# A change to a kernel

A Trainium2 kernel in Tile for eight cores. Each change is traced through the code before it is run; then its result is given, and at the end why.

## The inputs

From the reference program:

~~~python
kernel_name = 'mk_recurrent_d2_jaxref_r8_4d415b'
~~~

The reference program's inputs, by name, type and shape, before any split over the cores:

~~~text
L0_attn_x: bfloat16 [4, 512, 128]
L0_attn_global_token: bfloat16 [1, 1, 128]
L0_attn_qkv_w: bfloat16 [384, 128]
L0_attn_proj_w: bfloat16 [128, 128]
L0_attn_proj_b: bfloat16 [128]
L0_ffn_router_weight: bfloat16 [8, 128]
L0_ffn_router_bias: bfloat16 [8]
L0_ffn_gate_up_proj: bfloat16 [8, 128, 512]
L0_ffn_gate_up_bias: bfloat16 [8, 512]
L0_ffn_down_proj: bfloat16 [8, 256, 128]
L0_ffn_down_bias: bfloat16 [8, 128]
L1_attn_w_qkv: bfloat16 [3072, 128]
L1_attn_w_out: bfloat16 [128, 1024]
L1_attn_rel_bias: bfloat16 [255, 16]
L1_ffn_router_W: bfloat16 [128, 15]
L1_ffn_router_b: bfloat16 [15]
L1_ffn_sW1: bfloat16 [128, 128]
L1_ffn_sb1: bfloat16 [128]
L1_ffn_sW2: bfloat16 [128, 128]
L1_ffn_sb2: bfloat16 [128]
L1_ffn_eW1: bfloat16 [15, 128, 128]
L1_ffn_eb1: bfloat16 [15, 128]
L1_ffn_eW2: bfloat16 [15, 128, 128]
L1_ffn_eb2: bfloat16 [15, 128]
~~~

## The kernel

This version passes the check below.

~~~python
import numpy as np
import ml_dtypes
from concourse import bass, mybir
F32 = mybir.dt.float32
F16 = mybir.dt.float16
BF16 = mybir.dt.bfloat16
AF = mybir.ActivationFunctionType
ALU = mybir.AluOpType
AX = mybir.AxisListType
MASK = -30000.0
DLO, DHI, NOK = 1e-30, 1e30, 128 * 32
GROUPS = [list(range(8))]
SILU7 = float(7.0 * 1.702 / (1.0 + np.exp(-7.0 * 1.702)))
def input_shard_spec():
    return {"L0_attn_x": (("core_a", "core_b"), None, None)}
def _consts():
    c = {}
    c["i16"] = np.eye(128, dtype=np.float16)
    j = np.zeros((128, 128), np.float16)
    for r in range(64):
        j[r, 63 - r] = 1.0
        j[64 + r, 64 + 63 - r] = 1.0
    bm = np.zeros((128, 16), np.float16)
    for r in range(128):
        bm[r, r // 8] = 1.0
    ksel = np.zeros((128, 128), np.float16)
    for h in range(4):
        for r in range(7):
            ksel[r, 32 * h + 8 + r] = 1.0
    selm = np.zeros((128, 4, 128), np.float16)
    bmpad = np.zeros((128, 4, 16), np.float16)
    for g in range(4):
        for jj in range(4):
            selm[4 * g + jj, g, 32 * jj + 14] = 1.0
            bmpad[32 * jj : 32 * jj + 8, g, 4 * g + jj] = 1.0
            bmpad[32 * jj + 14, g, 4 * g + jj] = 1.0
    c["pk"] = np.concatenate([bm, bmpad.reshape(128, 64), selm.reshape(128, 512), j], axis=1)
    bv = np.zeros((16, 16, 32), np.float16)
    for h in range(16):
        bv[h, h, 0:9] = 1.0
    c["bv"] = bv.reshape(16, 512)
    kaq = np.zeros((2, 8, 770), np.float16)
    ka, qb = kaq[:, :, 0:513], kaq[:, :, 513:770]
    sel = np.zeros((2, 128, 64), np.float32)
    for par in range(2):
        if par == 0:
            for r in range(4):
                ka[par, r, 128 * r + 64 : 128 * r + 128] = MASK
        ka[par, 4, 0] = MASK
        ka[par, 5, 128:512] = MASK
        ka[par, 6, :] = 1.0
        grp = np.zeros(257, int) - 1
        grp[1:256] = np.arange(1, 256) // 64
        for r in range(4):
            qb[par, r] = (grp == r).astype(np.float16)
        c0 = np.zeros(257)
        c0[0] = c0[256] = 1
        qb[par, 4] = 1.0 if par == 1 else 1.0 - c0
        qb[par, 5] = c0 if par == 1 else 0.0
        for u in range(64):
            sel[par, 64 * par + u, u] = 1.0
    kaq = np.einsum("rm,prn->pmn", ksel[0:8].astype(np.float32), kaq.astype(np.float32)).astype(np.float16)
    c["kaq"] = kaq
    c["sel"] = sel.astype(ml_dtypes.bfloat16)
    return c
def kernel(tc, ins, outs):
    nc = tc.nc
    out = outs[0]
    C = {k: nc.inline_tensor(v, name="kc_" + k) for k, v in _consts().items()}
    import contextlib
    ctx = contextlib.ExitStack()
    with ctx:
        W = ctx.enter_context(tc.tile_pool(name="w", bufs=1))
        A = ctx.enter_context(tc.tile_pool(name="a", bufs=1))
        gub = W.tile([128, 8, 256], BF16, name="gub")
        nc.gpsimd.memset(gub[:], 0.0)
        pid = nc.partition_id()
        par = pid % 2
        bat = pid // 2
        T = ctx.enter_context(tc.tile_pool(name="t", bufs=3))
        c0x = contextlib.ExitStack()
        PB0 = c0x.enter_context(tc.tile_pool(name="pb0", bufs=2, space=bass.MemoryType.PSUM))
        PM0 = c0x.enter_context(tc.tile_pool(name="pm0", bufs=4, space=bass.MemoryType.PSUM))
        psum = [PB0, PM0]
        def pbig(dt=F32):
            return psum[0].tile([128, 1024], dt, name="big", tag="big")
        def pmm(shape=(128, 512), dt=F32):
            return psum[1].tile(list(shape), dt, name="mm", tag="mm")
        def th(a):
            return a.tensor if hasattr(a, "tensor") else a
        mm = nc.tensor.matmul
        V = nc.vector
        mhalf = W.tile([128, 4], F32, name="mhalf")
        V.memset(mhalf[:], -0.5)
        ones16 = W.tile([128, 256], F16, name="ones16")
        V.memset(ones16[:], 1.0)
        dummy = W.tile([128, 1], F32, name="dummy")
        nc.scalar.activation(dummy[:], mhalf[:, 0:1], AF.Exp)
        warm = pbig()
        for _ in range(20):
            mm(warm[:, 0:256], lhsT=ones16[:, 0:128], rhs=ones16[:], start=True, stop=True)
        x = ins["L0_attn_x"]
        xn_t = A.tile([128, 4, 128], BF16, name="x_nat")
        nc.sync.dma_start(out=xn_t[1:128, :, :], in_=bass.AP(th(x), 0, [[128, 127], [128 * 128, 4], [1, 128]]))
        nc.scalar.dma_start(out=xn_t[0:1, 1:4, :], in_=bass.AP(th(x), 127 * 128, [[128, 1], [128 * 128, 3], [1, 128]]))
        nc.scalar.dma_start(out=xn_t[0:1, 0, :], in_=x[0, 511:512, :])
        def load(name, shape, src, eng=nc.sync, dt=BF16):
            t = W.tile(shape, dt, name=name)
            eng.dma_start(out=t[:], in_=src)
            return t
        i16 = load("i16", [128, 128], C["i16"][:, :], nc.sync, F16)
        wqkv0 = load("wqkv0", [128, 3, 128], ins["L0_attn_qkv_w"].rearrange("(w o) c -> o w c", w=3))
        kaq = load("kaq", [128, 770], C["kaq"][bass.ds(par, 1), :, :].rearrange("a p u -> (a p) u"), nc.gpsimd, F16)
        ka = kaq[:, 0:513]
        qb = kaq[:, 513:770]
        gT = load("gT", [128, 1], ins["L0_attn_global_token"].rearrange("a b c -> c (a b)"), nc.scalar)
        rw0 = load("rw0", [8, 128], ins["L0_ffn_router_weight"][:, :], nc.scalar)
        pk = load("pk", [128, 720], C["pk"][:, :], nc.sync, F16)
        bm128 = pk[:, 0:16]
        bmpad = pk[:, 16:80].rearrange("p (g m) -> p g m", g=4)
        selm = pk[:, 80:592].rearrange("p (g m) -> p g m", g=4)
        j16 = pk[:, 592:720]
        sel = load("sel", [128, 64], C["sel"][bass.ds(par, 1), :, :].rearrange("a p u -> (a p) u"), nc.gpsimd)
        gup = W.tile([128, 8, 512], BF16, name="gup")
        gsrc = ins["L0_ffn_gate_up_proj"].rearrange("e h n -> h e n")
        nc.sync.dma_start(out=gup[:, 0:4, 256:512], in_=gsrc[:, 0:4, 256:512])
        gbt = th(ins["L0_ffn_gate_up_bias"])
        rb0 = load("rb0", [128, 8], bass.AP(th(ins["L0_ffn_router_bias"]), 0, [[0, 128], [1, 8]]))
        gbu = load("gbu", [16, 128], bass.AP(gbt, 256, [[512, 8], [128, 2], [1, 128]]))
        nc.sync.dma_start(out=gup[:, 4:8, 256:512], in_=gsrc[:, 4:8, 256:512])
        nc.sync.dma_start(out=gub[0:1, :, :], in_=bass.AP(gbt, 0, [[4096, 1], [512, 8], [1, 256]]))
        bv = load("bv", [16, 16, 32], C["bv"].rearrange("p (g m) -> p g m", g=16), nc.sync, F16)
        pw0 = load("pw0", [128, 128], ins["L0_attn_proj_w"][:, :])
        rbias = load("rbias", [128, 2, 16], bass.AP(th(ins["L1_attn_rel_bias"]), 0, [[16, 128], [127 * 16, 2], [1, 16]]))
        w1s = ins["L1_attn_w_qkv"].rearrange("(d w h) c -> d w h c", w=3, h=16)
        w1 = load("w1qk", [64, 2, 16, 128], w1s[:, 0:2, :, :])
        w1v = load("w1v", [64, 16, 128], w1s[:, 2, :, :])
        wo1 = load("wo1", [128, 1024], ins["L1_attn_w_out"][:, :])
        nc.sync.dma_start(out=gup[:, 0:4, 0:256], in_=gsrc[:, 0:4, 0:256])
        nc.sync.dma_start(out=gup[:, 4:8, 0:256], in_=gsrc[:, 4:8, 0:256])
        dwn = W.tile([128, 8, 2, 128], BF16, name="dwn")
        dsrc = ins["L0_ffn_down_proj"].rearrange("e (i p) h -> p e i h", p=128)
        for q in range(2):
            nc.sync.dma_start(out=dwn[:, 4 * q : 4 * q + 4, :, :], in_=dsrc[:, 4 * q : 4 * q + 4, :, :])
        dwb = load("dwb", [8, 128], ins["L0_ffn_down_bias"][:, :])
        pb0 = load("pb0", [128, 128], bass.AP(th(ins["L0_attn_proj_b"]), 0, [[0, 128], [1, 128]]))
        wpad = W.tile([128, 2, 16, 32], BF16, name="wpad")
        V.memset(wpad[:], 0.0)
        ibf = W.tile([128, 128], BF16, name="ibf")
        V.tensor_copy(ibf[:], i16[:])
        zer = W.tile([128, 256], F16, name="zer")
        nc.gpsimd.memset(zer[:], 0.0)
        i32 = W.tile([128, 128], F32, name="i32")
        V.tensor_copy(i32[:], i16[:])
        def lnorm(src, k, dst, nm, split=True):
            st = T.tile([128, k, 6], F32, name=nm + "st")
            mv = T.tile([128, k, 2], F32, name=nm + "mv")
            ve = T.tile([128, k], F32, name=nm + "ve")
            rs = T.tile([128, k], F32, name=nm + "rs")
            for i in range(k):
                V.bn_stats(st[:, i, :], src[:, i, :])
                V.bn_aggr(mv[:, i, :], st[:, i, :])
            V.tensor_scalar(ve[:], mv[:, :, 1], 1e-5, None, ALU.add)
            pw = nc.gpsimd.tensor_tensor(rs[:], ve[:], mhalf[:, 0:k], ALU.pow)
            if split:
                nb = T.tile([128, k], F32, name=nm + "nb")
                V.scalar_tensor_tensor(nb[:], mv[:, :, 0], -1.0, rs[:], ALU.mult, ALU.mult)
            for i in range(k):
                if i % 2 == 0 or not split:
                    V.tensor_scalar(dst[:, i, :], src[:, i, :], mv[:, i, 0:1], rs[:, i : i + 1], ALU.subtract, ALU.mult)
                else:
                    nc.scalar.activation(dst[:, i, :], src[:, i, :], AF.Identity, scale=rs[:, i : i + 1], bias=nb[:, i : i + 1])
            return pw.ins
        E = mybir.EngineType
        ctx.enter_context(tc.manual_schedule(engines={E.PE}))
        wp = pmm((128, 1024), BF16)
        for w in range(3):
            nc.tensor.transpose(wp[:, 128 * w : 128 * w + 128], wqkv0[:, w, :], ibf[:])
        wvk = W.tile([128, 2, 128], BF16, name="wvk")
        nc.scalar.copy(wpad[:, :, :, 0:8], wp[:, 0:256].rearrange("p (w h d) -> p w h d", w=2, h=16))
        nc.scalar.copy(wvk[:].rearrange("p a b -> p (a b)"), wp[:, 128:384])
        for _ in range(7):
            mm(warm[:, 0:256], lhsT=ones16[:, 0:128], rhs=ones16[:], start=True, stop=True)
        rwp = pmm((128, 8), BF16)
        nc.tensor.transpose(rwp[:], rw0[:], ibf[0:8, 0:8])
        rw0t = W.tile([128, 8], F32, name="rw0t")
        nc.scalar.copy(rw0t[:], rwp[:])
        kgp = pmm((128, 1))
        mm(kgp[:], lhsT=wvk[:, 0, :], rhs=gT[:], start=True, stop=True)
        xn32 = A.tile([128, 4, 128], F32, name="xn32")
        xT = A.tile([128, 512], F16, name="xT")
        xo32 = A.tile([128, 256], F32, name="xo32")
        xo16 = A.tile([128, 257], F16, name="xo16")
        kgbd = T.tile([128, 16], F16, name="kgbd")
        u0 = T.tile([128, 16], F16, name="u0")
        dveman = contextlib.ExitStack()
        dveman.enter_context(tc.manual_schedule(engines={E.DVE}))
        pow0 = lnorm(xn_t, 4, xn32, "l0", False)
        xtp = pmm()
        for i in range(4):
            nc.tensor.transpose(xtp[:, 128 * i : 128 * i + 128], xn32[:, i, :], i32[:])
        nc.scalar.copy(xT[:], xtp[:])
        V.tensor_scalar(kgbd[:], bm128, kgp[:, 0:1], None, ALU.mult)
        up_ = pmm((128, 16))
        mm(up_[:], lhsT=wqkv0[:, 0, :], rhs=kgbd[:], start=True, stop=True)
        V.tensor_copy(u0[:], up_[:])
        xown = xT[:].rearrange("c (p h u) -> c p h u", p=4, h=2)[:, :, bass.ds(par, 1), :]
        V.tensor_copy(xo16[:, 0:256].rearrange("c (p h u) -> c p h u", p=4, h=1), xown)
        V.tensor_copy(xo16[:, 256:257], xo16[:, 0:1])
        xown = xtp[:].rearrange("c (p h u) -> c p h u", p=4, h=2)[:, :, bass.ds(par, 1), :]
        nc.scalar.copy(xo32[:].rearrange("c (p h u) -> c p h u", p=4, h=1), xown)
        negm0 = A.tile([128, 257], F16, name="negm0")
        va = A.tile([128, 4, 16, 32], F16, name="va")
        vg = A.tile([128, 16, 32], F16, name="vg")
        pg = A.tile([128, 257], BF16, name="pg")
        ext = W.tile([16, 768], F16, name="ext")
        xm = A.tile([128, 512], F16, name="xm")
        v1 = A.tile([128, 4, 16, 65], F16, name="v1")
        cw1 = A.tile([128, 2, 16], F32, name="cw1")
        with tc.issue_after(pow0):
            nc.gpsimd.memset(negm0[:], 0.0)
            nc.gpsimd.memset(vg[:], 0.0)
            nc.gpsimd.memset(va[:], 0.0)
            nc.gpsimd.memset(va[:, :, :, 8:9], 1.0)
            nc.gpsimd.memset(pg[:], 0.0)
            nc.gpsimd.memset(ext[:], 0.0)
            nc.gpsimd.memset(xm[96:128, :], 1.0)
            nc.gpsimd.memset(v1[:, :, :, 64:65], 1.0)
            nc.gpsimd.memset(cw1[:], 1.0)
        qT = A.tile([128, 4, 257], F16, name="qT")
        kT = A.tile([128, 4, 512], F16, name="kT")
        def wk(g):
            return wpad[:, 1, 4 * g : 4 * g + 4, :].rearrange("p a b -> p (a b)")
        def wq(g):
            return wpad[:, 0, 4 * g : 4 * g + 4, :].rearrange("p a b -> p (a b)")
        def kproj(g):
            kp = pmm()
            mm(kp[:], lhsT=wk(g), rhs=xT[:], start=True, stop=True)
            V.tensor_tensor(kT[:, g, :], kp[:], ka[:, 0:512], ALU.add)
        def qproj(g):
            qp = pmm((128, 257))
            mm(qp[:], lhsT=wq(g), rhs=xo16[:], start=True, stop=False)
            mm(qp[:], lhsT=selm[:, g, :], rhs=negm0[:], start=False, stop=True)
            V.tensor_tensor(qT[:, g, :], qp[:], qb, ALU.add)
        lg_ = A.tile([128, 4, 16], F16, name="lg_")
        def kglobal():
            kc = pmm((128, 4, 1))
            for g in range(4):
                mm(kc[:, g, :], lhsT=wk(g), rhs=gT[:], start=True, stop=True)
            kgs = T.tile([128, 4, 1], F16, name="kgs")
            V.tensor_tensor(kgs[:], kc[:], ka[:, 512:513].unsqueeze(1).to_broadcast([128, 4, 1]), ALU.add)
            V.tensor_tensor(lg_[:], bmpad, kgs[:].to_broadcast([128, 4, 16]), ALU.mult)
        def vproj():
            vp = pmm()
            for i in range(4):
                mm(vp[:, 128 * i : 128 * i + 128], lhsT=xT[:, 128 * i : 128 * i + 128], rhs=wvk[:, 1, :], start=True, stop=True)
            V.tensor_copy(va[:, :, :, 0:8], vp[:].rearrange("p (k h d) -> p k h d", k=4, h=16))
            gb = T.tile([128, 16], BF16, name="gb")
            V.tensor_copy(gb[:], gT[:].to_broadcast([128, 16]))
            vgp = pmm((16, 128))
            mm(vgp[:], lhsT=gb[:], rhs=wvk[:, 1, :], start=True, stop=True)
            V.tensor_copy(vg[0:16, :, :], bv[:])
            V.tensor_tensor(vg[0:16, :, 0:8], vgp[:].rearrange("p (h d) -> p h d", h=16), bv[:, :, 0:8], ALU.mult)
        SC = float(8 ** -0.5)
        koff = [0, 256, 449, 578]
        kq0 = [1, 64, 128, 192]
        kw = [256, 193, 129, 65]
        pts = [None] * 4
        def scores(g, piece):
            rnd, b = piece // 2, piece % 2
            if piece == 0:
                pts[g] = T.tile([128, 4, 643], BF16, name="PT", bufs=4)
            pt = pts[g]
            wid = 449 if rnd == 0 else 194
            sp = pbig()
            for kt in (2 * rnd, 2 * rnd + 1):
                for j in (2 * b, 2 * b + 1):
                    o = 512 * (j % 2) + koff[kt] - koff[2 * rnd]
                    mm(
                        sp[:, o : o + kw[kt]],
                        lhsT=kT[32 * j : 32 * j + 32, g, 128 * kt : 128 * kt + 128],
                        rhs=qT[32 * j : 32 * j + 32, g, kq0[kt] : 257],
                        start=True,
                        stop=True,
                        tile_position=(32 * j, 0),
                    )
            nc.scalar.activation(
                pt[:, 2 * b : 2 * b + 2, koff[2 * rnd] : koff[2 * rnd] + wid],
                sp[:].rearrange("p (j c) -> p j c", j=2)[:, :, 0:wid],
                AF.Exp,
                scale=SC,
            )
        osb0 = A.tile([128, 4, 257], F32, name="osb0")
        def pv0(g):
            pt = pts[g]
            ot = pmm((128, 257))
            mm(ot[:, 1:257], lhsT=vg[:, 4 * g : 4 * g + 4, :].rearrange("p a b -> p (a b)"), rhs=pg[:, 1:257], start=True, stop=False, skip_group_check=True)
            for kt in range(4):
                for j in range(4):
                    mm(
                        ot[32 * j : 32 * j + 32, kq0[kt] : 257],
                        lhsT=va[:, kt, 4 * g + j, :],
                        rhs=pt[:, j, koff[kt] : koff[kt] + kw[kt]],
                        start=False,
                        stop=(kt == 3),
                        skip_group_check=True,
                        tile_position=(0, 32 * j),
                    )
            V.tensor_copy(osb0[:, g, 1:257], ot[:, 1:257])
        def router(lg_ps, rb, E, k, dst, nm):
            lg = T.tile([128, 2, E], F32, name=nm + "lg")
            V.tensor_tensor(lg[:], lg_ps, rb.unsqueeze(1).to_broadcast([128, 2, E]), ALU.add)
            t8 = T.tile([128, 2, 8], F32, name=nm + "t8")
            ng = T.tile([128, 2], F32, name=nm + "ng")
            ex = T.tile([128, 2, E], F32, name=nm + "ex")
            sm = T.tile([128, 2], F32, name=nm + "sm")
            for i in range(2):
                V.max(t8[:, i, :], lg[:, i, :])
            V.tensor_scalar(ng[:], t8[:, :, 0], -1.0, None, ALU.mult)
            for i in range(2):
                nc.scalar.activation(ex[:, i, :], lg[:, i, :], AF.Exp, bias=ng[:, i : i + 1], accum_out=sm[:, i : i + 1])
            rc = T.tile([128, 2], F32, name=nm + "rc")
            V.reciprocal(rc[:], sm[:])
            for i in range(2):
                V.scalar_tensor_tensor(dst[:, i, :], lg[:, i, :], t8[:, i, k - 1 : k], ex[:, i, :], ALU.is_ge, ALU.mult)
                V.tensor_scalar(dst[:, i, :], dst[:, i, :], rc[:, i : i + 1], None, ALU.mult)
        act_up = (0, 1, 4, 5, 6, 7)
        uall = A.tile([128, 8, 512], F16, name="uall")
        acts = A.tile([128, 8, 512], F16, name="acts")
        def ffn_up(e):
            up = pmm()
            for i in range(2):
                mm(up[:, 256 * i : 256 * i + 256], lhsT=gup[:, e, 256 + 128 * i : 384 + 128 * i], rhs=xo16[:, 0:256], start=True, stop=True)
            for i in range(2):
                uo, ui, ub = uall[:, e, 256 * i : 256 * i + 256], up[:, 256 * i : 256 * i + 256], ubias[:, 2 * e + i : 2 * e + i + 1]
                if e not in act_up:
                    V.tensor_scalar(uo, ui, ub, 8.0, ALU.add, ALU.min)
                else:
                    nc.scalar.activation(uo, ui, AF.Identity, bias=ub)
            if e not in act_up:
                V.tensor_scalar(uall[:, e, :], uall[:, e, :], -6.0, None, ALU.max)
            else:
                V.tensor_scalar(uall[:, e, :], uall[:, e, :], 8.0, -6.0, ALU.min, ALU.max)
        def ffn_ucw(e):
            uv = uall[:, e, :].rearrange("p (i n) -> p i n", i=2)
            eng = nc.gpsimd if e < 5 else V
            eng.tensor_tensor(uv, uv, cwb0[:, e : e + 1, :].to_broadcast([128, 2, 256]), ALU.mult)
        def s0max():
            s0p = pmm((16, 257))
            mm(s0p[:], lhsT=u0[:], rhs=xo16[:], start=True, stop=True)
            V.tensor_scalar(negm0[0:16, :], s0p[:], -1.0, 0.0, ALU.mult, ALU.min)
        def ubias_prep():
            gbp = pmm((128, 32), BF16)
            nc.tensor.transpose(gbp[:, 0:16], gbu[:], ibf[0:16, 0:16])
            V.tensor_scalar(ubias[:], gbp[:, 0:16], 1.0, None, ALU.add)
        ubias = W.tile([128, 16], F32, name="ubias")
        s0max()
        kproj(0)
        kproj(1)
        ubias_prep()
        ffn_up(0)
        qproj(0)
        qproj(1)
        scores(0, 0)
        scores(0, 1)
        dveman.close()
        kproj(2)
        lg0 = pmm((128, 2, 8))
        for i in range(2):
            mm(lg0[:, i, :], lhsT=xo32[:, 128 * i : 128 * i + 128], rhs=rw0t[:], start=True, stop=True)
        cw0 = A.tile([128, 2, 8], F32, name="cw0")
        router(lg0[:], rb0[:], 8, 2, cw0, "r0")
        scores(0, 2)
        qproj(2)
        kproj(3)
        scores(0, 3)
        scores(1, 0)
        qproj(3)
        scores(1, 1)
        kglobal()
        vproj()
        scores(1, 2)
        ffn_up(1)
        cwt_ps = pmm((16, 256))
        for i in range(2):
            nc.tensor.transpose(cwt_ps[0:8, 128 * i : 128 * i + 128], cw0[:, i, :], i32[:])
        cwT0 = A.tile([8, 256], F16, name="cwT0")
        V.tensor_copy(cwT0[:], cwt_ps[0:8, :])
        cwd0 = nc.dram_tensor("cwd0", [8, 256], F16)
        nc.sync.dma_start(out=cwd0[:, :], in_=cwT0[:])
        cwb0 = A.tile([128, 8, 256], F16, name="cwb0")
        cwd = nc.sync.dma_start(out=cwb0[:], in_=bass.AP(cwd0[:, :].tensor, 0, [[0, 128], [256, 8], [1, 256]]))
        scores(1, 3)
        scores(2, 0)
        def pglobal():
            sgp = pmm((16, 257))
            for g in range(4):
                mm(sgp[:], lhsT=lg_[:, g, :], rhs=qT[:, g, :], start=(g == 0), stop=(g == 3))
            nc.scalar.activation(pg[0:16, 1:257], sgp[:, 1:257], AF.Exp, scale=SC)
        pglobal()
        scores(2, 1)
        with tc.issue_after(cwd.ins):
            ew1 = W.tile([128, 16, 128], BF16, name="ew1")
            nc.sync.dma_start(out=ew1[:, 0:15, :], in_=ins["L1_ffn_eW1"].rearrange("e d h -> d e h"))
            nc.sync.dma_start(out=ew1[:, 15, :], in_=ins["L1_ffn_sW1"][:, :])
            rw1 = load("rw1", [128, 15], ins["L1_ffn_router_W"][:, :])
            rb1 = load("rb1", [128, 15], bass.AP(th(ins["L1_ffn_router_b"]), 0, [[0, 128], [1, 15]]))
            eb1 = W.tile([16, 128], BF16, name="eb1")
            nc.sync.dma_start(out=eb1[0:15, :], in_=ins["L1_ffn_eb1"][:, :])
            nc.sync.dma_start(out=eb1[15:16, :], in_=ins["L1_ffn_sb1"].rearrange("(a h) -> a h", a=1))
            ew2 = W.tile([128, 16, 128], BF16, name="ew2")
            nc.sync.dma_start(out=ew2[:, 0:15, :], in_=ins["L1_ffn_eW2"].rearrange("e d h -> d e h"))
            nc.sync.dma_start(out=ew2[:, 15, :], in_=ins["L1_ffn_sW2"][:, :])
            eb2 = W.tile([16, 128], BF16, name="eb2")
            nc.sync.dma_start(out=eb2[0:15, :], in_=ins["L1_ffn_eb2"][:, :])
            nc.sync.dma_start(out=eb2[15:16, :], in_=ins["L1_ffn_sb2"].rearrange("(a h) -> a h", a=1))
        rbp = pmm((16, 256), BF16)
        nc.tensor.transpose(rbp[:, 0:128], rbias[:, 0, :], ibf[:])
        nc.tensor.transpose(rbp[:, 128:256], rbias[:, 1, :], ibf[:])
        rbl = W.tile([16, 1], F32, name="rbl")
        V.tensor_copy(rbl[:], rbp[:, 255:256])
        V.tensor_scalar(ext[:, 1:128], rbp[:, 0:127], rbl[:, 0:1], None, ALU.subtract)
        V.tensor_scalar(ext[:, 128:256], rbp[:, 128:256], rbl[:, 0:1], None, ALU.subtract)
        extd = nc.dram_tensor("extd", [16, 768], F16)
        nc.sync.dma_start(out=extd[:, :], in_=ext[:])
        bT = W.tile([128, 16, 256], F16, name="bT")
        et = extd[:, :].tensor
        nc.sync.dma_start(out=bT[0:64, :, :], in_=bass.AP(et, 1 + 192 - 64 * par, [[1, 64], [768, 16], [1, 256]]))
        nc.sync.dma_start(out=bT[64:128, :, :], in_=bass.AP(et, 1 + 64 - 64 * par, [[1, 64], [768, 16], [1, 256]]))
        nc.gpsimd.memset(bT[:, :, 0:1], 0.0)
        pwt = pmm((128, 128), BF16)
        nc.tensor.transpose(pwt[:], pw0[:], ibf[:])
        pwT = W.tile([128, 128], BF16, name="pwT")
        V.tensor_copy(pwT[:], pwt[:])
        w1k = W.tile([64, 16, 128], F16, name="w1k")
        nc.gpsimd.tensor_tensor(w1k[:], w1[:, 1, :, :], w1[:, 1, :, 127:128].to_broadcast([64, 16, 128]), ALU.subtract)
        scores(2, 2)
        ffn_up(2)
        scores(2, 3)
        scores(3, 0)
        pv0(0)
        scores(3, 1)
        pv0(1)
        scores(3, 2)
        ffn_up(3)
        c0b = W.tile([16, 256], F16, name="c0b")
        V.tensor_copy(c0b[:], ext[:, bass.ds(448 * par, 256)])
        V.memset(c0b[:, 0:1], 0.0)
        c0tp = pmm((128, 2, 16), F16)
        for k in range(2):
            nc.tensor.transpose(c0tp[:, k, :], c0b[:, 128 * k : 128 * k + 128], i16[0:16, 0:16])
        c0T = W.tile([128, 2, 16], F16, name="c0T")
        V.tensor_copy(c0T[:], c0tp[:])
        scores(3, 3)
        for e in range(4):
            ffn_ucw(e)
        pv0(2)
        wvp = pmm((128, 1024), BF16)
        for h in range(16):
            nc.tensor.transpose(wvp[:, 64 * h : 64 * h + 64], w1v[:, h, :], ibf[0:64, 0:64])
        wvT = W.tile([128, 1024], BF16, name="wvT")
        V.tensor_copy(wvT[:], wvp[:])
        wop = pmm((128, 1024), BF16)
        for k in range(8):
            nc.tensor.transpose(wop[:, 128 * k : 128 * k + 128], wo1[:, 128 * k : 128 * k + 128], ibf[:])
        woT = W.tile([128, 1024], BF16, name="woT")
        V.tensor_copy(woT[:], wop[:])
        def gate(e):
            gp = pbig()
            for ee in range(2):
                for i in range(2):
                    go = gp[:, 512 * ee + 256 * i : 512 * ee + 256 * i + 256]
                    mm(go, lhsT=gup[:, e + ee, 128 * i : 128 * i + 128], rhs=xo16[:, 0:256], start=True, stop=False)
                    mm(go, lhsT=gub[:, e + ee, 128 * i : 128 * i + 128], rhs=ones16[:, 0:256], start=False, stop=True)
            z = T.tile([128, 1024], F16, name="z", bufs=2)
            nc.scalar.activation(z[:], gp[:], AF.Silu, scale=1.702)
            V.tensor_scalar(z[:], z[:], SILU7, 1.0 / 1.702, ALU.min, ALU.mult)
            V.tensor_tensor(
                acts[:, e : e + 2, :].rearrange("p a b -> p (a b)"), z[:], uall[:, e : e + 2, :].rearrange("p a b -> p (a b)"), ALU.mult
            )
        def down(e):
            for i in range(2):
                for ee in range(2):
                    for k in range(2):
                        mm(
                            facc[i][:],
                            lhsT=acts[:, e + ee, 256 * k + 128 * i : 256 * k + 128 * i + 128],
                            rhs=dwn[:, e + ee, k, :],
                            start=False,
                            stop=(e + ee == 7 and k == 1),
                            skip_group_check=True,
                        )
        mh = W.tile([128, 16, 128], F16, name="mh")
        def mproj(q):
            mp = pbig()
            for k in range(8):
                h = 8 * q + k
                mm(mp[:, 128 * k : 128 * k + 128], lhsT=w1[:, 0, h, :], rhs=w1k[:, h, :], start=True, stop=True)
            nc.scalar.activation(mh[:, 8 * q : 8 * q + 8, :].rearrange("p a b -> p (a b)"), mp[:], AF.Copy, scale=0.125)
        o0 = A.tile([128, 2, 128], F16, name="o0")
        o0T = A.tile([128, 256], F16, name="o0T")
        so0 = A.tile([128, 2, 128], F32, name="so0")
        ok = A.tile([128, 2, 16], F16, name="ok")
        def attn_norm(check):
            V.tensor_copy(osb0[:, :, 0:1], osb0[:, :, 256:257])
            for t in range(2):
                tp = pmm((128, 4, 128))
                for g in range(4):
                    nc.tensor.transpose(tp[:, g, :], osb0[:, g, 128 * t : 128 * t + 128], i32[:])
                tv = tp[:].rearrange("p g (j e) -> p (g j) e", j=4)
                rc0 = T.tile([128, 16, 1], F32, name="rc0")
                V.reciprocal(rc0[:], tv[:, :, 8:9])
                V.tensor_tensor(o0[:, t, :].rearrange("p (h d) -> p h d", h=16), tv[:, :, 0:8], rc0[:].to_broadcast([128, 16, 8]), ALU.mult)
                if check:
                    lo = T.tile([128, 16, 1], F32, name="lo")
                    V.tensor_scalar(lo[:], tv[:, :, 8:9], DLO, None, ALU.is_ge)
                    V.scalar_tensor_tensor(ok[:, t, :].unsqueeze(2), tv[:, :, 8:9], DHI, lo[:], ALU.is_le, ALU.mult)
        def attn_proj():
            otp = pmm((128, 256), F16)
            for t in range(2):
                nc.tensor.transpose(otp[:, 128 * t : 128 * t + 128], o0[:, t, :], i16[:])
            V.tensor_copy(o0T[:], otp[:])
            sp0 = pmm((128, 2, 128))
            for t in range(2):
                mm(sp0[:, t, :], lhsT=o0T[:, 128 * t : 128 * t + 128], rhs=pwT[:], start=True, stop=False)
                mm(sp0[:, t, :], lhsT=i16[:], rhs=pb0[:], start=False, stop=True)
            nc.scalar.copy(so0[:], sp0[:])
        gate(0)
        pv0(3)
        ffn_up(4)
        mproj(0)
        gate(2)
        attn_norm(True)
        ffn_up(5)
        ffn_up(6)
        ffn_ucw(4)
        ffn_ucw(5)
        gate(4)
        ffn_up(7)
        ffn_ucw(6)
        ffn_ucw(7)
        okp = pmm((1, 32))
        mm(okp[:], lhsT=ones16[:, 0:1], rhs=ok[:].rearrange("p a b -> p (a b)"), start=True, stop=True)
        okf = T.tile([1, 1], F32, name="okf")
        V.tensor_reduce(okf[:], okp[:], AX.X, ALU.add)
        oki = A.tile([1, 1], mybir.dt.int32, name="oki")
        V.tensor_copy(oki[:], okf[:])
        gate(6)
        attn_proj()
        mproj(1)
        okr = nc.values_load(oki[0:1, 0:1], min_val=0, max_val=128 * 32)
        xop = pmm((128, 2, 128))
        for p in range(4):
            mm(xop[64 * (p % 2) : 64 * (p % 2) + 64, p // 2, :], lhsT=sel[:], rhs=xn_t[:, p, :], start=True, stop=True)
        xo = A.tile([128, 2, 128], F32, name="xo")
        V.tensor_copy(xo[:], xop[:])
        facc = [pmm((128, 128)) for _ in range(2)]
        for i in range(2):
            mm(facc[i][:], lhsT=cwT0[:, 128 * i : 128 * i + 128], rhs=dwb[:], start=True, stop=False, skip_group_check=True)
        down(0)
        down(2)
        down(4)
        down(6)
        g0 = A.tile([128, 2, 128], F32, name="g0")
        for i in range(2):
            nc.scalar.activation(g0[:, i, :], facc[i][:], AF.Silu)
        nc.scalar.activation(dummy[:], g0[:, 1, 0:1], AF.Exp, scale=0.0)
        warm2 = pmm()
        for _ in range(16):
            mm(warm2[:, 0:256], lhsT=ones16[:, 0:128], rhs=ones16[:], start=True, stop=True)
        with tc.If(okr < NOK):
            negx = A.tile([128, 257], F16, name="negx")
            nc.gpsimd.memset(negx[:], 0.0)
            for t in range(2):
                qc = slice(1 + 128 * t, 129 + 128 * t)
                mx = T.tile([128, 2, 16], F32, name="mx")
                gl = pmm((128, 16))
                for g in range(4):
                    mm(gl[:], lhsT=qT[:, g, qc], rhs=lg_[:, g, :], start=(g == 0), stop=(g == 3))
                V.tensor_copy(mx[:, 1, :], gl[:])
                for g in range(4):
                    for j in range(4):
                        sq = pmm()
                        mm(sq[:], lhsT=qT[32 * j : 32 * j + 32, g, qc], rhs=kT[32 * j : 32 * j + 32, g, :], start=True, stop=True, tile_position=(32 * j, 0))
                        V.tensor_reduce(mx[:, 0, 4 * g + j : 4 * g + j + 1], sq[:], AX.X, ALU.max)
                mn = T.tile([128, 16], F16, name="mn")
                V.tensor_tensor(mx[:, 0, :], mx[:, 0, :], mx[:, 1, :], ALU.max)
                V.tensor_scalar(mn[:], mx[:, 0, :], -1.0, None, ALU.mult)
                mtp = pmm((16, 128), F16)
                nc.tensor.transpose(mtp[:], mn[:], i16[:])
                V.tensor_copy(negx[0:16, qc], mtp[:])
            V.tensor_copy(negx[0:16, 0:1], negx[0:16, 256:257])
            for g in range(4):
                qp = pmm((128, 257))
                mm(qp[:], lhsT=selm[:, g, :], rhs=negx[:], start=True, stop=True)
                V.tensor_tensor(qT[:, g, :], qp[:], qT[:, g, :], ALU.add)
            pglobal()
            for g in range(4):
                for piece in range(4):
                    scores(g, piece)
                pv0(g)
            attn_norm(False)
            attn_proj()
        x1 = A.tile([128, 2, 128], F32, name="x1")
        V.tensor_tensor(x1[:], so0[:], g0[:], ALU.mult)
        V.tensor_tensor(x1[:], x1[:], xo[:], ALU.add)
        xn1 = A.tile([128, 2, 128], F16, name="xn1")
        lnorm(x1, 2, xn1, "l1")
        x1tp = pmm((128, 256), F16)
        for t in range(2):
            nc.tensor.transpose(x1tp[:, 128 * t : 128 * t + 128], xn1[:, t, :], i16[:])
        x1T = A.tile([128, 256], F16, name="x1T")
        V.tensor_copy(x1T[:], x1tp[:])
        c0x.close()
        psum[0] = ctx.enter_context(tc.tile_pool(name="pb", bufs=3, space=bass.MemoryType.PSUM))
        psum[1] = ctx.enter_context(tc.tile_pool(name="pm", bufs=2, space=bass.MemoryType.PSUM))
        ev1 = A.tile([128, 8, 256], F16, name="ev1")
        with tc.collective(replica_groups=GROUPS, shared_outs=[ev1[:]], sems=1) as cc:
            (recv,) = cc.sems
            cc.remote_dma_broadcast_einops(ev1[:], x1T[:], remote_sem=recv, repeat="R p f -> S p R f")
            cc.wait_inc(recv, 16, acquire=[ev1[:]])
        xf = A.tile([128, 512], F16, name="xf")
        def spread():
            for dst, n in ((xm, 127), (xf, 128)):
                for h in range(2):
                    last = V.tensor_copy(
                        dst[0:n, :].rearrange("c (p h u) -> c h p u", p=4, h=2)[:, h : h + 1, :, :],
                        ev1[0:n, bass.ds(2 * bat + h, 1), :].rearrange("c h (p u) -> c h p u", p=4),
                    )
            return last.ins
        gbp = pmm((128, 16), BF16)
        nc.tensor.transpose(gbp[:], eb1[:], ibf[0:16, 0:16])
        ebias = W.tile([128, 16], F32, name="ebias")
        V.tensor_copy(ebias[:], gbp[:])
        G = []
        def gproj(q):
            gt = A.tile([128, 4, 256], F16, name=f"G{q}")
            gp = pbig()
            for k in range(4):
                mm(gp[:, 256 * k : 256 * k + 256], lhsT=mh[:, 4 * q + k, :], rhs=x1T[:], start=True, stop=True)
            if q != 1:
                nc.scalar.copy(gt[:].rearrange("p a b -> p (a b)"), gp[:])
            else:
                V.tensor_copy(gt[:].rearrange("p a b -> p (a b)"), gp[:])
            G.append(gt)
        hs = uall[:].rearrange("p e (a b) -> p (e a) b", a=2)
        def ffn1_up(e):
            hp = pbig()
            for k in range(4):
                mm(hp[:, 256 * k : 256 * k + 256], lhsT=ew1[:, e + k, :], rhs=x1T[:], start=True, stop=True)
            for k in range(4):
                nc.scalar.activation(hs[:, e + k, :], hp[:, 256 * k : 256 * k + 256], AF.Relu, bias=ebias[:, e + k : e + k + 1])
        def ffn1_cw(e):
            n = min(4, 15 - e)
            nc.gpsimd.tensor_tensor(hs[:, e : e + n, :], hs[:, e : e + n, :], cwb1[:, e : e + n, :], ALU.mult)
        g1 = A.tile([128, 2, 128], F32, name="g1")
        def ffn1_down():
            fa = pmm((128, 2, 128))
            for i in range(2):
                mm(fa[:, i, :], lhsT=cwT1[:, 128 * i : 128 * i + 128], rhs=eb2[:], start=True, stop=False)
                for e in range(16):
                    mm(fa[:, i, :], lhsT=hs[:, e, 128 * i : 128 * i + 128], rhs=ew2[:, e, :], start=False, stop=(e == 15))
            tnh = T.tile([128, 2, 128], F32, name="tnh", bufs=1)
            nc.scalar.activation(tnh[:], fa[:], AF.Tanh, scale=0.5)
            V.scalar_tensor_tensor(g1[:], tnh[:], 1.0, fa[:], ALU.add, ALU.mult)
        def vproj1(kt):
            vp = pbig()
            for k in range(2):
                mm(vp[:, 512 * k : 512 * k + 512], lhsT=xf[:, 128 * kt : 128 * kt + 128], rhs=wvT[:, 512 * k : 512 * k + 512], start=True, stop=True)
            nc.scalar.copy(v1[:, kt, :, 0:64], vp[:].rearrange("p (h d) -> p h d", h=16))
        nms = {}
        def pass1(c, t):
            if t == 0:
                nms[c] = T.tile([128, 2, 2], F16, name="nm")
            nm = nms[c]
            sp = pbig()
            for k in range(2):
                h = 2 * c + k
                so = sp[:, 512 * k : 512 * k + 512]
                mm(so, lhsT=G[h // 4][:, h % 4, 128 * t : 128 * t + 128], rhs=xm[:], start=True, stop=True)
                if t == 1:
                    mm(so[:, 0:256], lhsT=j16, rhs=bT[:, h, :], start=False, stop=True, skip_group_check=True)
            V.tensor_reduce(nm[:, t, :], sp[:].rearrange("p (k c) -> p k c", k=2), AX.X, ALU.max, negate=True)
        def maxima(c):
            nm = nms[c]
            V.tensor_copy(nm[0:1, 0, :], c0m[:, 2 * c : 2 * c + 2])
            nmp = pmm((2, 256), F16)
            for t in range(2):
                nc.tensor.transpose(nmp[:, 128 * t : 128 * t + 128], nm[:, t, :], i16[:])
            nmT = T.tile([2, 256], F16, name="nmT")
            V.tensor_copy(nmT[:], nmp[:])
            nc.sync.dma_start(out=G[c // 2][127:128, 2 * (c % 2) : 2 * (c % 2) + 2, :], in_=nmT[:])
        gc = W.tile([128, 16], F16, name="gc")
        def c0cols():
            for q in range(4):
                V.tensor_copy(gc[:, 4 * q : 4 * q + 4], G[q][:, :, 0])
        def c0max():
            cp = pmm((16, 512))
            mm(cp[:], lhsT=gc[:], rhs=xm[:], start=True, stop=True)
            mm(cp[:, 0:256], lhsT=i16[0:16, 0:16], rhs=c0b[:], start=False, stop=True, skip_group_check=True)
            cm = T.tile([16, 1], F16, name="cm", bufs=1)
            V.tensor_reduce(cm[:], cp[:], AX.X, ALU.max, negate=True)
            return cm
        def c0fin(cm):
            ct = pmm((1, 16), F16)
            nc.tensor.transpose(ct[:], cm[:], i16[0:16, 0:16])
            V.tensor_copy(c0m[:], ct[:])
        c0m = W.tile([1, 16], F16, name="c0m")
        ptl = {}
        def pass2(c, k):
            h = 2 * c + k
            g = G[h // 4][:, h % 4, :]
            sp = pbig()
            for kt in range(4):
                so = sp[:, 256 * kt : 256 * kt + 256]
                mm(so, lhsT=xm[:, 128 * kt : 128 * kt + 128], rhs=g, start=True, stop=True)
                if kt < 2:
                    mm(so[:, 128:256], lhsT=bT[:, h, 128 * kt : 128 * kt + 128], rhs=j16, start=False, stop=True, skip_group_check=True)
                    mm(so[:, 0:1], lhsT=i16[:], rhs=c0T[:, kt, h : h + 1], start=False, stop=True, skip_group_check=True)
            pt = T.tile([128, 4, 256], F16, name="pt", bufs=4)
            nc.scalar.activation(pt[:].rearrange("p a b -> p (a b)"), sp[:], AF.Exp)
            ptl[h] = pt
        oT = A.tile([128, 8, 256], F16, name="oT")
        def pv1(c):
            ops = pmm((128, 2, 2, 65))
            for k in range(2):
                h = 2 * c + k
                for t in range(2):
                    for kt in range(4):
                        mm(ops[:, t, k, :], lhsT=ptl[h][:, kt, 128 * t : 128 * t + 128], rhs=v1[:, kt, h, :], start=(kt == 0), stop=(kt == 3))
            rc = T.tile([128, 4, 1], F32, name="rc1")
            opv = ops[:].rearrange("p t k d -> p (t k) d")
            V.reciprocal(rc[:], opv[:, :, 64:65])
            osb = T.tile([128, 4, 64], F16, name="osb")
            V.tensor_tensor(osb[:], opv[:, :, 0:64], rc[:].to_broadcast([128, 4, 64]), ALU.mult)
            osbs[c] = osb
        osbs = {}
        def outT(c):
            osb = osbs.pop(c)
            tp = pmm((128, 256), F16)
            for t in range(2):
                nc.tensor.transpose(tp[:, 128 * t : 128 * t + 128], osb[:, 2 * t : 2 * t + 2, :].rearrange("p a b -> p (a b)"), i16[:])
            V.tensor_copy(oT[:, c, :], tp[:])
        gproj(0)
        gproj(1)
        lg1 = pmm((128, 2, 15))
        for i in range(2):
            mm(lg1[:, i, :], lhsT=x1T[:, 128 * i : 128 * i + 128], rhs=rw1[:], start=True, stop=True)
        arrived = spread()
        gproj(2)
        ffn1_up(0)
        gproj(3)
        if True:
            pass1(0, 0)
            pass1(0, 1)
            with tc.issue_after(arrived):
                c0cols()
                router(lg1[:], rb1[:], 15, 3, cw1[:, :, 0:15], "r1")
            cm = c0max()
            pass1(1, 0)
            pass1(1, 1)
            c0fin(cm)
            maxima(0)
            vproj1(0)
            vproj1(1)
            cwt1_ps = pmm((16, 256))
            for i in range(2):
                nc.tensor.transpose(cwt1_ps[:, 128 * i : 128 * i + 128], cw1[:, i, :], i32[:])
            cwT1 = A.tile([16, 256], F16, name="cwT1")
            nc.scalar.copy(cwT1[:], cwt1_ps[:])
            cwd1 = nc.dram_tensor("cwd1", [16, 256], F16)
            nc.sync.dma_start(out=cwd1[:, :], in_=cwT1[:])
            maxima(1)
            cwb1 = A.tile([128, 15, 256], F16, name="cwb1")
            nc.sync.dma_start(out=cwb1[:], in_=bass.AP(cwd1[:, :].tensor, 0, [[0, 128], [256, 15], [1, 256]]))
            pass1(2, 0)
            vproj1(2)
            pass1(2, 1)
            vproj1(3)
            s1p = None
            for c in range(8):
                pass2(c, 0)
                if c < 6:
                    maxima(c + 2)
                if c < 5:
                    pass1(c + 3, 0)
                if c > 0:
                    pv1(c - 1)
                pass2(c, 1)
                if c < 5:
                    pass1(c + 3, 1)
                if c in (0, 1, 2):
                    ffn1_up(4 * c + 4)
                if c in (1, 2, 3, 4):
                    ffn1_cw(4 * c - 4)
                if c > 0:
                    outT(c - 1)
                if c == 5:
                    ffn1_down()
            s1p = pmm((128, 2, 128))
            mm(s1p[:], lhsT=zer[:, 0:128], rhs=zer[:], start=True, stop=False, skip_group_check=True)
            for t in range(2):
                for k in range(7):
                    mm(s1p[:, t, :], lhsT=oT[:, k, 128 * t : 128 * t + 128], rhs=woT[:, 128 * k : 128 * k + 128], start=False, stop=False, skip_group_check=True)
            pv1(7)
            outT(7)
            for t in range(2):
                mm(s1p[:, t, :], lhsT=oT[:, 7, 128 * t : 128 * t + 128], rhs=woT[:, 896:1024], start=False, stop=True, skip_group_check=True)
        ob = A.tile([128, 2, 128], BF16, name="ob")
        for t in range(2):
            xo2 = T.tile([128, 128], F32, name="xo2", bufs=2)
            V.scalar_tensor_tensor(xo2[:], s1p[:, t, :], 0.5, g1[:, t, :], ALU.mult, ALU.mult)
            V.tensor_tensor(ob[:, t, :], xo2[:], x1[:, t, :], ALU.add)
        ev2 = [A.tile([128, 8, 128], BF16, name=f"ev2{t}") for t in range(2)]
        with tc.collective(replica_groups=GROUPS, shared_outs=[ev2[0][:], ev2[1][:]], sems=2) as cc:
            for t in range(2):
                cc.remote_dma_broadcast_einops(ev2[t][:], ob[:, t, :], remote_sem=cc.sems[t], repeat="R p f -> S p R f")
            for t in range(2):
                cc.wait_inc(cc.sems[t], 16, acquire=[ev2[t][:]])
        ot = th(out)
        BS = 512 * 128
        engs = [nc.sync, nc.scalar, nc.gpsimd]
        for p in range(4):
            r0 = 64 * (p % 2)
            evv = ev2[p // 2][:].rearrange("p (b h) c -> p b h c", h=2)
            for h in range(2):
                u0_ = 1 if p == 0 and h == 0 else 0
                tok = 128 * p + 64 * h - 1 + u0_
                engs[(2 * p + h) % 3].dma_start(
                    out=bass.AP(ot, tok * 128, [[128, 64 - u0_], [BS, 4], [1, 128]]),
                    in_=evv[r0 + u0_ : r0 + 64, :, h, :],
                )
        e4 = ev2[0][0:1, :, :].rearrange("p (b h) c -> p b h c", h=2)
        nc.gpsimd.dma_start(out=bass.AP(ot, 511 * 128, [[128, 1], [BS, 4], [1, 128]]), in_=e4[:, :, 0, :])
~~~

## The check

Each version is built for the chip and then run in the instruction-level simulator with its race detector on. The run must end, and the outputs must be finite and agree with the reference within bounds. A version can fail by a data race, a semaphore race, a deadlock, NaN or inf, wrong values, a read of memory that it has not written, or a refusal by the build. The simulator fills memory that was never written with NaN and refuses most reads of bytes that still belong to an earlier tile. Tile gives a tile its slot at its first write; tiles of one tag take their slots in the order in which the code first writes them, while other ready work may be reordered; a deadlock over slots is found when the kernel is built.

## Change 1, to the kernel above

~~~diff
--- before.py
+++ after.py
@@ -158,7 +158,8 @@
             ve = T.tile([128, k], F32, name=nm + "ve")
             rs = T.tile([128, k], F32, name=nm + "rs")
             for i in range(k):
-                V.bn_stats(st[:, i, :], src[:, i, :])
+                V.bn_stats(st[:, (i + 1) % k, :], src[:, (i + 1) % k, :])
+            for i in range(k):
                 V.bn_aggr(mv[:, i, :], st[:, i, :])
             V.tensor_scalar(ve[:], mv[:, :, 1], 1e-5, None, ALU.add)
             pw = nc.gpsimd.tensor_tensor(rs[:], ve[:], mhalf[:, 0:k], ALU.pow)
@@ -324,7 +325,7 @@
             for i in range(2):
                 V.scalar_tensor_tensor(dst[:, i, :], lg[:, i, :], t8[:, i, k - 1 : k], ex[:, i, :], ALU.is_ge, ALU.mult)
                 V.tensor_scalar(dst[:, i, :], dst[:, i, :], rc[:, i : i + 1], None, ALU.mult)
-        act_up = (0, 1, 4, 5, 6, 7)
+        act_up = (0, 6, 7)
         uall = A.tile([128, 8, 512], F16, name="uall")
         acts = A.tile([128, 8, 512], F16, name="acts")
         def ffn_up(e):
@@ -343,7 +344,7 @@
                 V.tensor_scalar(uall[:, e, :], uall[:, e, :], 8.0, -6.0, ALU.min, ALU.max)
         def ffn_ucw(e):
             uv = uall[:, e, :].rearrange("p (i n) -> p i n", i=2)
-            eng = nc.gpsimd if e < 5 else V
+            eng = nc.gpsimd if e < 6 else V
             eng.tensor_tensor(uv, uv, cwb0[:, e : e + 1, :].to_broadcast([128, 2, 256]), ALU.mult)
         def s0max():
             s0p = pmm((16, 257))
@@ -356,31 +357,31 @@
         ubias = W.tile([128, 16], F32, name="ubias")
         s0max()
         kproj(0)
+        qproj(0)
         kproj(1)
-        ubias_prep()
-        ffn_up(0)
-        qproj(0)
         qproj(1)
         scores(0, 0)
         scores(0, 1)
         dveman.close()
-        kproj(2)
+        ubias_prep()
+        ffn_up(0)
         lg0 = pmm((128, 2, 8))
         for i in range(2):
             mm(lg0[:, i, :], lhsT=xo32[:, 128 * i : 128 * i + 128], rhs=rw0t[:], start=True, stop=True)
         cw0 = A.tile([128, 2, 8], F32, name="cw0")
         router(lg0[:], rb0[:], 8, 2, cw0, "r0")
+        kproj(2)
         scores(0, 2)
         qproj(2)
         kproj(3)
         scores(0, 3)
+        ffn_up(1)
         scores(1, 0)
         qproj(3)
         scores(1, 1)
         kglobal()
         vproj()
         scores(1, 2)
-        ffn_up(1)
         cwt_ps = pmm((16, 256))
         for i in range(2):
             nc.tensor.transpose(cwt_ps[0:8, 128 * i : 128 * i + 128], cw0[:, i, :], i32[:])
@@ -397,8 +398,9 @@
             for g in range(4):
                 mm(sgp[:], lhsT=lg_[:, g, :], rhs=qT[:, g, :], start=(g == 0), stop=(g == 3))
             nc.scalar.activation(pg[0:16, 1:257], sgp[:, 1:257], AF.Exp, scale=SC)
+        ffn_up(2)
+        scores(2, 1)
         pglobal()
-        scores(2, 1)
         with tc.issue_after(cwd.ins):
             ew1 = W.tile([128, 16, 128], BF16, name="ew1")
             nc.sync.dma_start(out=ew1[:, 0:15, :], in_=ins["L1_ffn_eW1"].rearrange("e d h -> d e h"))
@@ -435,14 +437,15 @@
         w1k = W.tile([64, 16, 128], F16, name="w1k")
         nc.gpsimd.tensor_tensor(w1k[:], w1[:, 1, :, :], w1[:, 1, :, 127:128].to_broadcast([64, 16, 128]), ALU.subtract)
         scores(2, 2)
-        ffn_up(2)
+        ffn_up(3)
         scores(2, 3)
+        pv0(0)
         scores(3, 0)
-        pv0(0)
+        ffn_up(4)
         scores(3, 1)
         pv0(1)
         scores(3, 2)
-        ffn_up(3)
+        ffn_up(5)
         c0b = W.tile([16, 256], F16, name="c0b")
         V.tensor_copy(c0b[:], ext[:, bass.ds(448 * par, 256)])
         V.memset(c0b[:, 0:1], 0.0)
@@ -527,16 +530,13 @@
             nc.scalar.copy(so0[:], sp0[:])
         gate(0)
         pv0(3)
-        ffn_up(4)
-        mproj(0)
         gate(2)
         attn_norm(True)
-        ffn_up(5)
         ffn_up(6)
         ffn_ucw(4)
         ffn_ucw(5)
+        ffn_up(7)
         gate(4)
-        ffn_up(7)
         ffn_ucw(6)
         ffn_ucw(7)
         okp = pmm((1, 32))
@@ -545,8 +545,14 @@
         V.tensor_reduce(okf[:], okp[:], AX.X, ALU.add)
         oki = A.tile([1, 1], mybir.dt.int32, name="oki")
         V.tensor_copy(oki[:], okf[:])
+        facc = [pmm((128, 128)) for _ in range(2)]
+        for i in range(2):
+            mm(facc[i][:], lhsT=cwT0[:, 128 * i : 128 * i + 128], rhs=dwb[:], start=True, stop=False, skip_group_check=True)
+        mproj(0)
+        down(0)
         gate(6)
         attn_proj()
+        down(2)
         mproj(1)
         okr = nc.values_load(oki[0:1, 0:1], min_val=0, max_val=128 * 32)
         xop = pmm((128, 2, 128))
@@ -554,19 +560,13 @@
             mm(xop[64 * (p % 2) : 64 * (p % 2) + 64, p // 2, :], lhsT=sel[:], rhs=xn_t[:, p, :], start=True, stop=True)
         xo = A.tile([128, 2, 128], F32, name="xo")
         V.tensor_copy(xo[:], xop[:])
-        facc = [pmm((128, 128)) for _ in range(2)]
-        for i in range(2):
-            mm(facc[i][:], lhsT=cwT0[:, 128 * i : 128 * i + 128], rhs=dwb[:], start=True, stop=False, skip_group_check=True)
-        down(0)
-        down(2)
         down(4)
         down(6)
         g0 = A.tile([128, 2, 128], F32, name="g0")
         for i in range(2):
             nc.scalar.activation(g0[:, i, :], facc[i][:], AF.Silu)
-        nc.scalar.activation(dummy[:], g0[:, 1, 0:1], AF.Exp, scale=0.0)
         warm2 = pmm()
-        for _ in range(16):
+        for _ in range(10):
             mm(warm2[:, 0:256], lhsT=ones16[:, 0:128], rhs=ones16[:], start=True, stop=True)
         with tc.If(okr < NOK):
             negx = A.tile([128, 257], F16, name="negx")
@@ -604,6 +604,10 @@
         x1 = A.tile([128, 2, 128], F32, name="x1")
         V.tensor_tensor(x1[:], so0[:], g0[:], ALU.mult)
         V.tensor_tensor(x1[:], x1[:], xo[:], ALU.add)
+        nc.scalar.activation(dummy[:], x1[:, 1, 0:1], AF.Exp, scale=0.0)
+        warm3 = pmm()
+        for _ in range(10):
+            mm(warm3[:, 0:256], lhsT=ones16[:, 0:128], rhs=ones16[:], start=True, stop=True)
         xn1 = A.tile([128, 2, 128], F16, name="xn1")
         lnorm(x1, 2, xn1, "l1")
         x1tp = pmm((128, 256), F16)
@@ -748,21 +752,24 @@
             mm(lg1[:, i, :], lhsT=x1T[:, 128 * i : 128 * i + 128], rhs=rw1[:], start=True, stop=True)
         arrived = spread()
         gproj(2)
+        gproj(3)
         ffn1_up(0)
-        gproj(3)
         if True:
             pass1(0, 0)
             pass1(0, 1)
             with tc.issue_after(arrived):
+                router(lg1[:], rb1[:], 15, 3, cw1[:, :, 0:15], "r1")
                 c0cols()
-                router(lg1[:], rb1[:], 15, 3, cw1[:, :, 0:15], "r1")
+            vproj1(0)
+            pass1(1, 0)
             cm = c0max()
-            pass1(1, 0)
+            vproj1(1)
             pass1(1, 1)
+            vproj1(2)
             c0fin(cm)
             maxima(0)
-            vproj1(0)
-            vproj1(1)
+            pass1(2, 0)
+            vproj1(3)
             cwt1_ps = pmm((16, 256))
             for i in range(2):
                 nc.tensor.transpose(cwt1_ps[:, 128 * i : 128 * i + 128], cw1[:, i, :], i32[:])
@@ -770,13 +777,10 @@
             nc.scalar.copy(cwT1[:], cwt1_ps[:])
             cwd1 = nc.dram_tensor("cwd1", [16, 256], F16)
             nc.sync.dma_start(out=cwd1[:, :], in_=cwT1[:])
+            pass1(2, 1)
             maxima(1)
             cwb1 = A.tile([128, 15, 256], F16, name="cwb1")
             nc.sync.dma_start(out=cwb1[:], in_=bass.AP(cwd1[:, :].tensor, 0, [[0, 128], [256, 15], [1, 256]]))
-            pass1(2, 0)
-            vproj1(2)
-            pass1(2, 1)
-            vproj1(3)
             s1p = None
             for c in range(8):
                 pass2(c, 0)
~~~

### Trace

**Step 1. The diff in order.**
- `lnorm`: all `bn_stats` come first, rotated by one; `bn_aggr` gets its own loop. Tiles `st`, `mv`.
- `act_up` shrinks to `(0, 6, 7)`, so experts 1, 4 and 5 evacuate `up` on VectorE.
- `ffn_ucw`: expert 5 goes to GpSimd.
- Start of attention 0: `qproj(0)` moves ahead of `kproj(1)`; `ubias_prep` and `ffn_up(0)` move behind `dveman.close()`; `kproj(2)` moves behind the router.
- `ffn_up(1..5)`, `pglobal` and `pv0(0)` are reordered (tags `mm`, `big`).
- Tail of layer 0: `mproj(0)`, `ffn_up(7)`, `facc`, `down(0)` and `down(2)` move; two `mm` slots are held longer.
- The `dummy` Exp moves behind `x1`; `warm2` has 10 trips; `warm3` is new (tag `mm`).
- Layer 1: `gproj(3)`, `router`, `c0cols`, `vproj1`, `pass1(2,*)`, `c0max` are reordered (tags `big` with 3 slots, `mm` with 2, `nm` with 3).

**Step 2. `lnorm`.** Is every `st` row written before its aggregate? For k=4 the trips write rows 1, 2, 3, 0. For k=2 they write 1, 0. Both source and destination use the same index, and `V.bn_aggr(mv[:, i, :], st[:, i, :])` runs after all of them. The rotation covers each row once.

**Step 3. `act_up`.** For e=1 the lines are `V.tensor_scalar(uo, ui, ub, 8.0, ALU.add, ALU.min)` and then a max with -6.0. The old path was bias, then min 8 and max -6. The value is the same apart from fp16 rounding. Operands: `ui` is PSUM fp32, `ub` is a [128,1] fp32 SBUF column, `uo` is SBUF fp16. One tensor input comes from PSUM, which VectorE may read. Legal.

**Step 4. `ffn_ucw(5)` on GpSimd.** Its operands are `uall` and `cwb0`, both SBUF, so the Trainium skill's PSUM ban on GpSimd is not touched. `cwb0` is written by the `cwd` DMA earlier in the code. Callers: `ffn_up(5)` now precedes `c0b`, and `ffn_ucw(5)` comes after `ffn_up(6)`. `gate(4)` reads `uall[:, 4:6]` after both `ffn_ucw(4)` and `ffn_ucw(5)`. For experts 0 to 3, `ffn_up(3)` is behind `scores(2, 2)`, ahead of `for e in range(4): ffn_ucw(e)`, and `gate(0)` follows. `ffn_up(7)` stands before `ffn_ucw(7)` and `gate(6)`. Each expert keeps the order up, weight, gate.

**Step 5. First scores.** PE and DVE are both in code order here. PE: s0p, kp0, qp0, kp1, qp1. DVE: `negm0`, kT0, qT0, kT1, qT1. `qproj(0)` reads `negm0`, written by `s0max` just before, over the GpSimd memset. Can the four `mm` slots cycle? `xtp` ends with the ACT copy into `xo32`, which waits on nothing later; every other tile is released by the next DVE instruction in the same order. No instruction waits on a later one. `ubias` has its tile before `s0max()`, and `ubias_prep()` still precedes `ffn_up(0)`, its first reader.

**Step 6. Router, kproj(2), pglobal.** `lg0` needs `xo32` and `rw0t`, both earlier. `kproj(2)` still precedes `scores(2, 0)`. `pglobal` needs all `qT` and `lg_`: `qproj(3)` and `kglobal()` are earlier. `pv0(0)` reads `pg`, written by `pglobal`, and `va`/`vg` from `vproj`; its four pieces `scores(0, 0..3)` are done. PT has 4 buffers for 4 groups. `ffn_up(4)` and `ffn_up(5)` read `gup[:, 4:8, 256:512]`, whose DMA is issued near the top and depends on no compute. Clean.

**Step 7. `facc` held longer.** Slots of `mm`: 4. After `okp` is reduced, `facc[0]` and `facc[1]` take two and stay until `g0`. Before that come `otp`, `sp0` and `xop`, three tiles for two remaining slots. Does `xop` wait on `facc`? `otp` is released by the copy into `o0T`, which stands before `sp0`'s matmuls consume it; `sp0` by `nc.scalar.copy(so0[:], sp0[:])`. Slots come from a free pool, so `xop` takes one of these, not `facc`'s. `mproj` and `gate` use `big`, with two slots each released by ACT. `warm2` comes after `xop` was copied or after `g0`. No cycle closes.

**Step 8. Accumulation in `facc`.** The bias matmul has `start=True` and each tile is its own bank, padded. Later `down` matmuls run with `start=False`. Interleaved matmuls of `mproj`, `gate`, `otp` land in other banks, so their `first_mm` clears, which the Trainium skill on PSUM confines to the bank written, miss `facc`. `down(0)` needs `acts[0:2]` (`gate(0)`), `down(2)` needs `gate(2)`, `down(4)` `gate(4)`, `down(6)` `gate(6)`: all earlier. The last stop is at `e + ee == 7`, and `g0` follows.

**Step 9. The If and after.** `facc` is last read before the If. Inside it `so0` may be rewritten, and x1 is computed later. `dummy` reads finite `x1` with scale 0, giving exp(0). `warm3` is written by PE only, from `ones16`; a [128,512] fp32 tile is one bank, and its first 256 columns are used. Nothing reads it, and its last matmul frees it, before `c0x.close()`. `x1tp` follows in another slot.

**Step 10. Layer 1 order of G row 127.** `xm[127]` is 1, and row 127 of G is 0 because `w1k` subtracts its column 127; `maxima(c)` overwrites it by DMA. So `pass1(c)` and `c0cols` must be earlier in code. `c0cols()` comes after all four `gproj` and before `maxima(0)`. `pass1(1,0)` and `pass1(1,1)` precede `maxima(1)`. `pass1(2,0)` and `pass1(2,1)` touch G[1] heads 4, 5, written only by `maxima(2)` in the loop's first trip. `maxima(0)` reads `c0m`, and `c0fin(cm)` is the line before. All hold.

**Step 11. Slots in layer 1.** `nm` has three: c=0,1,2 are live at most; `pass1(3,0)` comes after `maxima(0)` and `maxima(2)`. `mm` has two: `lg1` is freed by the router's first add, which waits only for `arrived` and data; `cp` is reduced into `cm`; then `ct`, `nmp`, `cwt1_ps` are each short. `big` has three, and `vproj1` is released by ACT copies that wait for nothing later on PE. `cwt1_ps` reads `cw1` after the router and its column-15 memset. The loop's first trip meets `v1` complete, with `vproj1(3)` ahead of it; `pv1(0)` comes at c=1.

**Step 12. Weighing.** No fault was found. The riskiest new access is the long hold of `facc` across `otp`, `sp0` and `xop`; it is closed by `nc.scalar.copy(so0[:], sp0[:])` and `V.tensor_copy(o0T[:], otp[:])`, which return slots without `down(6)`. Second is `pass1(2,*)` against `maxima`, closed by disjoint G tiles. The forecast is a pass, with a slot deadlock as the residual risk.

Verdict before the run: it passes the check (chance of passing: 87 in 100).

### Result

The version passed the check.

## Why change 1 passed

A near version deadlocked:

~~~text
concourse.bass_interp.DeadlockException: Deadlock detected!
Tile mm_870 (needed by I-866, BassTileConditionalBlock from kernel.py::571) is waiting for a slot of tag 'mm' (without tag= or offset=, a tile's tag is its name) of pool 'pm0' (bufs=4); only 1 of that tag's slots is held (by mm_855), but this control-flow block can't start until as many are free as its body uses.
If the tiles on a line above must be live at the same time, raise bufs= for their tag or give some of them another tag.
Core 0, ins I-1214, InstTensorTensor from kernel.py::605 deadlocked waiting for instruction I-1212, InstTensorCopy from kernel.py::530 to complete in instruction I-1214
[cut]
~~~

From that version to this one:

~~~diff
--- before.py
+++ after.py
@@ -606,6 +606,7 @@
         V.tensor_tensor(x1[:], x1[:], xo[:], ALU.add)
         nc.scalar.activation(dummy[:], x1[:, 1, 0:1], AF.Exp, scale=0.0)
+        warm3 = pmm()
         for _ in range(10):
-            mm(warm2[:, 0:256], lhsT=ones16[:, 0:128], rhs=ones16[:], start=True, stop=True)
+            mm(warm3[:, 0:256], lhsT=ones16[:, 0:128], rhs=ones16[:], start=True, stop=True)
         xn1 = A.tile([128, 2, 128], F16, name="xn1")
         lnorm(x1, 2, xn1, "l1")
~~~

The weakest place is the new warm-up behind the conditional. `tc.If(okr < NOK)` is scheduled as one unit, and the near version's message states that it can't start until as many slots of tag `mm` are free as its body uses. The pool has `bufs=4`, so an `mm` tile that stays live across the block withholds a slot.

In the near version the ten matmuls behind `x1` write `warm2`, a tile allocated and first written before the block. Its last use then lies after the block, so its slot (likely the one held by mm_855) cannot return beforehand. The block waits for the slot, and the matmuls that would free it stand behind the block. The message accordingly shows one slot held and the block waiting.

Here `warm3 = pmm()` gives the later matmuls their own tile, first written after the block. `warm2` ends with its ten matmuls ahead of `with tc.If(okr < NOK)`. `facc` ends with `g0`, `xop` with the copy into `xo`, and `sp0` with `nc.scalar.copy(so0[:], sp0[:])`, all ahead of the block, so its slots can all come free. The remaining moves keep producers ahead of readers.

On a chip. No chip run of this version is shown, and a pass in the simulator leaves that open.

The trace in hindsight. The forecast was right, but the trace reached it without the deciding rule. Step 9 came nearest: "`warm3` is written by PE only" and "its last matmul frees it, before `c0x.close()`". Both are true, yet it set only `facc` against the If and never asked whether `warm2` is live across it. Step 12 ranked the hold of `facc` first; that hold ends at `g0`, ahead of the block.

Step 7's "`otp` is released by the copy into `o0T`, which stands before `sp0`'s matmuls consume it" holds, since those matmuls read `o0T`. Its "`warm2` comes after `xop` was copied or after `g0`" does not follow: the slot that `sp0` gives back after `nc.scalar.copy(so0[:], sp0[:])` can serve `warm2` as well. Step 11's "`nm` has three: c=0,1,2 are live at most" checks: `maxima(0)` precedes `pass1(3, 0)`. The pass settles the residual slot-deadlock doubt.

To carry over. When work is added behind a Tile conditional block, check that no tile of a tag the block's body uses, other than a tile the body itself uses, is first written before the block and last used after it by work that cannot be reordered ahead of the block (as on PE, which is in code order here), unless the pool still has as many slots free as the body uses, since the block needs those before it starts.
